# A change to a kernel

A Trainium2 kernel in raw Bass. Each change is traced through the code before it is run; then its result is given, and at the end why.

## The inputs

The reference program's inputs, by name, type and shape:

~~~text
x: float32 [64, 32, 512]
itok_Bx16_0_63: int32 [64, 16]
itok_B_207_1644: int32 [64]
itok_B_0_7: int32 [64]
itok_B_0_23: int32 [64]
itok_B_4_50: int32 [64]
L0_cond_Wq: float32 [4096, 512]
L0_cond_Wk: float32 [1024, 512]
L0_cond_Wv: float32 [1024, 512]
L0_cond_Wo: float32 [512, 4096]
L0_cond_q_norm_w: float32 [128]
L0_cond_k_norm_w: float32 [128]
L0_cond_k_cache: float32 [64, 32, 8, 128]
L0_cond_v_cache: float32 [64, 32, 8, 128]
L1_cond_W: float32 [512, 512]
L1_cond_Wr: float32 [8, 512]
L1_cond_A: float32 [8, 16, 512]
L1_cond_B: float32 [8, 512, 16]
L2_cond_W: float32 [512, 512]
L2_cond_b: float32 [512]
L2_cond_lora_As: float32 [32, 512, 16]
L2_cond_lora_Bs: float32 [32, 16, 512]
L3_cond_A: float32 [64, 512, 16]
L3_cond_B: float32 [64, 16, 512]
~~~

## The kernel

This version passes the check below. Parts that the changes do not touch are left out, as marked.

~~~python
from contextlib import ExitStack
import concourse.bass as bass
from concourse import mybir
from concourse.alu_op_type import AluOpType as ALU
ACT = mybir.ActivationFunctionType
AX = mybir.AxisListType
F32 = mybir.dt.float32
F32R = mybir.dt.float32r
I32 = mybir.dt.int32
U32 = mybir.dt.uint32
P = 128
B, S, D = 64, 32, 512
DC = D // P
TOK = B * S
TB = P // S
NT = TOK // P
HQ, HK, HD = 32, 8, 128
REP = HQ // HK
NPP, PSIZE, PAGES = 16, 32, 64
L = NPP * PSIZE
KEYS = L + S
KC = L // P
ROWS = REP * S
SLICE = 512
NQ, NK, NV = HQ * HD // SLICE, HK * HD // SLICE, HK * HD // SLICE
NSL = NQ + NK + NV
HS = SLICE // HD
HALF = HD // 2
SCALE = float(HD) ** -0.5
RMS_EPS = 1e-6
NEG = -1e30
OWN_KEY = -3.0e9
E, R1 = 8, 16
LANG_BIAS = 5.0
MOE_SCALING = 2.0
R2, LORA_SCALING = 16, 2.0
R3 = 16
TWO_PI_HI, TWO_PI_MID, TWO_PI_LO = 6.28125, 0.0019350051879882812, 3.0199157663446332e-07
ROUND = 12582912.0
PI_IN = 3.1415925
def at_least(engine, sem, value):
    if not (isinstance(value, int) and value <= 0):
        engine.wait_ge(sem, value)
def decoder(nc, x_t, x_rows, w_qkv, wo_t, q_norm_w, k_norm_w, inv_freq, k_pages, v_rows, block_table, seqlens,
            lang, slot2, slot3, w1_t, wr_a_t, b1_rows, w2_t, bias2, a2_rows, b2_rows, b3_rows, a3_rows, out):
    with ExitStack() as whole:
        def sem(name):
            return whole.enter_context(nc.semaphore(name))
        ident = whole.enter_context(nc.sbuf_tensor("ident", [P, P], F32))
        q_dram = nc.dram_tensor("q_spill", (B, HD, HQ * S), F32, kind="Internal").ap()
        k_dram = nc.dram_tensor("k_spill", (B, HD, HK * S), F32, kind="Internal").ap()
        v_dram = nc.dram_tensor("v_spill", (TOK, HK * HD), F32, kind="Internal").ap()
        o_dram = nc.dram_tensor("o_spill", (B, HD, HQ * S), F32, kind="Internal").ap()
        with ExitStack() as ctx:
            def sb(name, shape, dt=F32):
                return ctx.enter_context(nc.sbuf_tensor(name, shape, dt))
            seq_f = sb("seq_f", [P, B])
            pages = sb("pages", [P, B * NPP], I32)
            page_row = sb("page_row", [P, B * KC], I32)
            in_page_i = sb("in_page_i", [P, 1], I32)
            key_index = sb("key_index", [P, KEYS])
# ... lines 62 to 67 left out
def project(nc, sem, ident, seq_f, pages, page_row, in_page_i, key_index, x_t, w_qkv, q_norm_w, k_norm_w, inv_freq,
            block_table, seqlens, q_dram, k_dram, v_dram):
    MM_BANKS = 4
    QUARTER = 4
    PAIRS = NSL // 2
    PS = 2 * NT
    with ExitStack() as ctx:
        def sb(name, shape, dt=F32):
            return ctx.enter_context(nc.sbuf_tensor(name, shape, dt))
# ... lines 77 to 101 left out
        TRIG = NT * HALF
        def trig_view(ap):
            return ap.rearrange("p (t f) -> p t f", f=HALF)
# ... lines 105 to 110 left out
        acc = [ctx.enter_context(nc.psum_tensor(f"acc{i}", [P, SLICE], F32)) for i in range(MM_BANKS)]
        flip = [ctx.enter_context(nc.psum_tensor(f"flip{i}", [P, SLICE], F32)) for i in range(2)]
# ... lines 113 to 128 left out
        summed = sem("summed")
# ... lines 130 to 139 left out
        KIND = ["q"] * (NQ // 2) + ["k"] * (NK // 2) + ["v"] * (NV // 2)
        QKS = (NQ + NK) * NT
        def over_pairs(engine, emit):
            emit(0, "q", None)
            with engine.Fori(1, NQ // 2) as p:
                emit(p, "q", "q")
            for p in range(NQ // 2, PAIRS):
                emit(p, KIND[p], KIND[p - 1])
        with nc.Block() as block:
            @block.sync
            def _(sp):
                sp.dma_start(w_raw[:, 0], w_qkv[0]).then_inc(w_in[0], 16)
                sp.dma_start(x_raw[:, 0], x_t[0]).then_inc(x_in[0], 16)
                sp.dma_start(seq_i[:, :], seqlens.partition_broadcast(P)).then_inc(consts_in, 16)
                sp.dma_start(freq[:, :], inv_freq.partition_broadcast(P)).then_inc(consts_in, 16)
                sp.dma_start(norm_q[:, :], q_norm_w.partition_broadcast(P)).then_inc(consts_in, 16)
                sp.dma_start(norm_k[:, :], k_norm_w.partition_broadcast(P)).then_inc(consts_in, 16)
                sp.dma_start(pages[:, :], block_table.partition_broadcast(P)).then_inc(consts_in, 16)
                sp.dma_start(x_raw[:, 1], x_t[1]).then_inc(x_in[1], 16)
                sp.dma_start(w_raw[:, 1], w_qkv[1]).then_inc(w_in[1], 16)
                for q in range(2, NT // QUARTER):
                    sp.wait_ge(x_split, q - 1)
                    sp.dma_start(x_raw[:, q % 2], x_t[q]).then_inc(x_in[q % 2], 16)
                def emit(p, kind, before):
                    for par in range(2):
                        s = p * 2 + par
                        if kind != "v":
                            sp.wait_ge(w_split, DC * s + DC)
                            sp.dma_start(w_raw[:, par], w_qkv[bass.ds(s + 2, 1)].rearrange("a p c n -> (a p) c n")
                                         if not isinstance(s, int) else w_qkv[s + 2]).then_inc(w_in[par], 16)
                        for g in range(NT // QUARTER):
                            buf = stage[:, g % 2]
                            if kind == "v":
                                sp.wait_ge(staged_v, NT * s - QKS + QUARTER * (g + 1))
                                n = s - NQ - NK
                                dst = v_dram[g * QUARTER * P:(g + 1) * QUARTER * P, n * SLICE:(n + 1) * SLICE]
                                sp.dma_start(dst.rearrange("(t p) n -> p t n", p=P),
                                             buf.rearrange("p (t n) -> p t n", n=SLICE)).then_inc(stored[g % 2], 16)
                            else:
                                sp.wait_ge(staged_qk, NT * s + QUARTER * (g + 1))
                                to, n = (q_dram, s) if kind == "q" else (k_dram, s - NQ)
                                b0 = g * QUARTER * TB
                                dst = to[b0:b0 + QUARTER * TB, :, bass.ds(n * HS * S, HS * S)]
                                sp.dma_start(dst.rearrange("b d n -> d b n"),
                                             buf.rearrange("p (b n) -> p b n", n=HS * S)).then_inc(stored[g % 2], 16)
                over_pairs(sp, emit)
                for i in range(2):
                    sp.wait_ge(stored[i], 16 * NSL * (NT // QUARTER) // 2)
            @block.gpsimd
            def _(pool):
                nc.gpsimd.memset(ident[:, :], 0.0).then_inc(ident_done, 1)
                pool.wait_ge(ident_done, 1)
                nc.gpsimd.affine_select(out=ident[:, :], in_=ident[:, :], compare_op=ALU.not_equal, fill=1.0,
                                        base=0, pattern=[[-1, P]], channel_multiplier=1).then_inc(ident_done, 1)
                pool.wait_ge(ident_done, 2)
                for i in range(TB):
                    nc.gpsimd.iota(in_page_i[PSIZE * i:PSIZE * (i + 1), :], [[0, 1]], base=0, channel_multiplier=1)\
                        .then_inc(iota_done, 1)
                pool.wait_ge(iota_done, TB)
                nc.gpsimd.iota(key_i[:, :], [[1, L]], base=0, channel_multiplier=0).then_inc(iota_done, 1)
                def split(s, par, c):
                    nc.gpsimd.tensor_copy(w_hi[:, par, c], w_raw[:, par, c]).then_inc(w_hi_done, 1)
                    pool.wait_ge(w_hi_done, DC * s + c + 1)
                    nc.gpsimd.tensor_sub(w_lo[:, par, c], w_raw[:, par, c], w_hi[:, par, c].bitcast(F32))\
                        .then_inc(w_split, 1)
                pool.wait_ge(w_in[0], 16)
                for c in range(DC):
                    split(0, 0, c)
                pool.wait_ge(trig_done, 3)
                pool.wait_ge(consts_in, 16 * 5)
                def table(to, trig, w):
                    nc.gpsimd.tensor_mul(to, trig[:, :, :], w.unsqueeze(1).broadcast_to([P, NT, HALF]))\
                        .then_inc(tables_k, 1)
                table(straight["k"][:, :, 0:HALF], cos, norm_k[:, 0:HALF])
                table(straight["k"][:, :, HALF:HD], cos, norm_k[:, HALF:HD])
                table(crossed["k"][:, :, 0:HALF], nsin, norm_k[:, HALF:HD])
                table(crossed["k"][:, :, HALF:HD], sin, norm_k[:, 0:HALF])
                pool.wait_ge(tables_k, 4)
                pool.wait_ge(tables_q, 4)
                def emit(p, kind, before):
                    for j in range(PS):
                        n = p * PS + j
                        par, t = j // NT, j % NT
                        s = p * 2 + par + 1
                        splits = t in (3, 6, 9, 12) and not (kind == "v" and par == 1)
                        if splits and t == 3:
                            pool.wait_ge(w_in[1 - par], 16 * p + 16 if par == 0 else 16 * p + 32)
                            at_least(pool, mm_done, NT * (s - 1))
                        lag = kind if j >= 2 else before
                        if lag in ("q", "k"):
                            m, i = n - 2, j % 2
                            pool.wait_ge(drained, m + 1)
                            at_least(pool, roped_done, m - 1)
                            cr = crossed[lag]
                            for lo, hi in ((0, HALF), (HALF, 0)):
                                last = nc.gpsimd.tensor_mul(
                                    part_c[:, i, :, lo:lo + HALF], normed[:, i, :, hi:hi + HALF],
                                    cr[:, (j - 2) % NT, lo:lo + HALF].unsqueeze(1).broadcast_to([P, HS, HALF]))
                            last.then_inc(crossed_done, 1)
                        if splits:
                            split(s, 1 - par, t // 3 - 1)
                over_pairs(pool, emit)
            @block.scalar
            def _(act):
                for q in range(NT // QUARTER):
                    act.wait_ge(x_in[q % 2], 16 * (q // 2 + 1))
                    cols = slice(q * QUARTER * P, (q + 1) * QUARTER * P)
                    nc.scalar.activation(x_hi[:, :, cols], x_raw[:, q % 2], ACT.Copy).then_inc(x_hi_done, 1)
                    if q == 0:
                        act.wait_ge(angles_done, 1)
                        nc.scalar.activation(sin[:, :, :], reduced[:, :, :], ACT.Sin).then_inc(trig_done, 1)
                        nc.scalar.activation(nsin[:, :, :], reduced[:, :, :], ACT.Sin, scale=-1.0).then_inc(trig_done, 1)
                        act.wait_ge(angles_done, 2)
                        nc.scalar.activation(cos[:, :, :], angle[:, :, :], ACT.Sin).then_inc(trig_done, 1)
                def emit(p, kind, before):
                    for j in range(PS):
                        n = p * PS + j
                        lag, i = (kind if j >= 1 else before), (j - 1) % 2
                        if lag in ("q", "k"):
                            act.wait_ge(summed, n)
                            nc.scalar.activation(rms[:, i], sumsq[:, i], ACT.Sqrt, bias=eps[:, 0:1], scale=1.0 / HD)\
                                .then_inc(rooted, 1)
                        if kind != "v":
                            act.wait_ge(mm_done, n + 1)
                            nc.scalar.activation(squares[:, j % 2], acc[j % MM_BANKS][:, :].rearrange(
                                "p (h d) -> p h d", d=HD), ACT.Square).then_inc(squared, 1)
                        if lag in ("q", "k"):
                            act.wait_ge(rstd_done, n)
                            at_least(act, roped_done, n - 2)
                            for h in range(HS):
                                last = nc.scalar.activation(normed[:, i, h],
                                                            acc[(j - 1) % MM_BANKS][:, h * HD:(h + 1) * HD],
                                                            ACT.Copy, scale=rstd[:, i, h:h + 1])
                            last.then_inc(drained, 1)
                        if kind == "v":
                            act.wait_ge(mm_done, n + 1)
                            t = j % NT
                            if t % QUARTER == 0:
                                g = t // QUARTER
                                s = p * 2 + j // NT
                                act.wait_ge(stored[g % 2], 16 * (s * 2 + g // 2))
                            nc.scalar.activation(stage[:, (t // QUARTER) % 2, (t % QUARTER) * SLICE:(t % QUARTER + 1) * SLICE],
                                                 acc[j % MM_BANKS][:, :], ACT.Copy).then_inc(staged_v, 1)
                over_pairs(act, emit)
            @block.vector
            def _(dve):
                steps = [0]
                def link(ins):
                    steps[0] += 1
                    ins.then_inc(table_step, 1)
                    dve.wait_ge(table_step, steps[0])
# ... lines 291 to 300 left out
                link(nc.vector.tensor_tensor(angle[:, :, :], pos[:, :].unsqueeze(2).broadcast_to([P, NT, HALF]),
                                             freq[:, :].unsqueeze(1).broadcast_to([P, NT, HALF]), ALU.mult))
                def reduce(to, quarter, last):
                    link(nc.vector.tensor_scalar(turns[:, :, :], angle[:, :, :], 1.0 / 6.283185307179586, quarter,
                                                 ALU.mult, ALU.add))
# ... lines 306 to 322 left out
                def lower(q):
                    dve.wait_ge(x_hi_done, q + 1)
                    cols = slice(q * QUARTER * P, (q + 1) * QUARTER * P)
                    nc.vector.tensor_tensor(x_lo[:, :, cols], x_raw[:, q % 2], x_hi[:, :, cols].bitcast(F32),
                                            ALU.subtract).then_inc(x_split, 1)
                lower(0)
                dve.wait_ge(trig_done, 3)
# ... lines 330 to 337 left out
                dve.wait_ge(tables_q, 4)
                def emit(p, kind, before):
                    if kind == "k":
                        dve.wait_ge(tables_k, 4)
                    for j in range(PS):
                        n = p * PS + j
                        if (kind if j >= 1 else before) in ("q", "k"):
                            i = (j - 1) % 2
                            dve.wait_ge(rooted, n)
                            nc.vector.reciprocal(rstd[:, i], rms[:, i]).then_inc(rstd_done, 1)
                        if kind != "v":
                            dve.wait_ge(squared, n + 1)
                            nc.vector.tensor_reduce(sumsq[:, j % 2], squares[:, j % 2], AX.X, ALU.add).then_inc(summed, 1)
                        lag = kind if j >= 2 else before
                        if lag in ("q", "k"):
                            m, i, t = n - 2, j % 2, (j - 2) % NT
                            at_least(dve, roped_done, m)
                            dve.wait_ge(drained, m + 1)
                            nc.vector.tensor_tensor(part_s[:, :, :], normed[:, i],
                                                    straight[lag][:, t].unsqueeze(1).broadcast_to([P, HS, HD]),
                                                    ALU.mult).then_inc(straight_done, 1)
                            dve.wait_ge(straight_done, m + 1)
                            dve.wait_ge(crossed_done, m + 1)
                            at_least(dve, flipped, m - 1)
                            nc.vector.tensor_tensor(roped[:, i], part_s[:, :, :], part_c[:, i], ALU.add)\
                                .then_inc(roped_done, 1)
                        lag = kind if j >= 4 else before
                        if lag in ("q", "k"):
                            m, t = n - 4, (j - 4) % NT
                            dve.wait_ge(flipped, m + 1)
                            g, s2 = t // QUARTER, (p * 2 + (j - 4) // NT) * 2
                            if t % QUARTER == 0:
                                at_least(dve, stored[g % 2], 16 * (s2 + g // 2))
                            to = stage[:, g % 2, (t % QUARTER) * SLICE:(t % QUARTER + 1) * SLICE]
                            nc.vector.tensor_copy(to.rearrange("p (b h s) -> p b h s", h=HS, s=S),
                                                  flip[j % 2][:, :].rearrange("p (h b s) -> p b h s", h=HS, s=S))\
                                .then_inc(staged_qk, 1)
                over_pairs(dve, emit)
            @block.tensor
            def _(pe):
                pe.wait_ge(ident_done, 2)
                def emit(p, kind, before):
                    for j in range(PS):
                        n = p * PS + j
                        par, t = j // NT, j % NT
                        if t == 0:
                            pe.wait_ge(w_split, DC * (p * 2 + par) + DC)
                        if isinstance(p, int) and p == 0 and par == 0 and t % QUARTER == 0:
                            pe.wait_ge(x_split, t // QUARTER + 1)
                        if kind == "v":
                            if j < MM_BANKS:
                                pe.wait_ge(drained, n - MM_BANKS + 1)
                            else:
                                pe.wait_ge(staged_v, j - MM_BANKS + 1)
                        else:
                            at_least(pe, drained, n - MM_BANKS + 1)
                        bank = acc[j % MM_BANKS][:, :]
                        for c in range(DC):
                            toks = slice(t * P, (t + 1) * P)
                            pe.matmul(bank, x_hi[:, c, toks], w_hi[:, par, c], start=c == 0, stop=False)
                            pe.matmul(bank, x_hi[:, c, toks], w_lo[:, par, c], start=False, stop=False)
                            last = pe.matmul(bank, x_lo[:, c, toks], w_hi[:, par, c], start=False, stop=c == DC - 1)
                        last.then_inc(mm_done, 1)
                        lag = kind if j >= 3 else before
                        if lag in ("q", "k"):
                            m, i = n - 3, (j - 3) % 2
                            pe.wait_ge(roped_done, m + 1)
                            at_least(pe, staged_qk, m - 1)
                            for h in range(HS):
                                last = pe.transpose(flip[i][:, h * P:(h + 1) * P], roped[:, i, h], ident[:, :])
                            last.then_inc(flipped, 1)
                over_pairs(pe, emit)
def attend(nc, sem, ident, seq_f, pages, page_row, in_page_i, key_index, k_pages, v_rows, q_dram, k_dram, v_dram, o_dram):
    UNITS = 2 * HK
    PAIRS = B // 2
    SLOTS = NPP + 1
    CUT = 9 * PSIZE
    BANK = 512
    with ExitStack() as ctx:
        def sb(name, shape, dt=F32):
            return ctx.enter_context(nc.sbuf_tensor(name, shape, dt))
        def ps(name, shape):
            return ctx.enter_context(nc.psum_tensor(name, shape, F32))
        q_t = sb("q_t", [P, 2, HK, ROWS])
        k_t = sb("k_t", [P, 2, SLOTS, HK, PSIZE])
        v_c = sb("v_c", [P, 2, KC, HK * HD])
        v_own = sb("v_own", [S, 2, HK * HD])
        v_row = sb("v_row", [P, 2, KC], I32)
        past = sb("past", [P, KEYS])
        mask = sb("mask", [P, 2, KEYS])
        scores = sb("scores", [P, 2, KEYS])
        probs = sb("probs", [P, 2, KEYS])
        neg_max = sb("neg_max", [P, 2])
        row_sum = sb("row_sum", [P, 2])
        inv_sum = sb("inv_sum", [P, 2])
        p_t = sb("p_t", [P, 2, KC, ROWS])
        p_t_own = sb("p_t_own", [S, 2, ROWS])
        o_t = sb("o_t", [P, 2, HK, ROWS])
        s_banks = [ps(f"s_bank{i}", [P, 2 * BANK]) for i in range(2)]
        s_run = [x[:, BANK - CUT:BANK - CUT + KEYS] for x in s_banks]
        pt_a = ps("pt_a", [P, BANK])
        pt_b = ps("pt_b", [P, BANK])
        o_banks = [ps(f"o_bank{i}", [P, BANK]) for i in range(2)]
        qk_in = [sem("qk_in0"), sem("qk_in1")]
        v_in = [sem("v_in0"), sem("v_in1")]
        v_own_in = [sem("v_own_in0"), sem("v_own_in1")]
        v_named = sem("v_named")
        past_done = sem("past_done")
        scored = sem("scored")
        masked_in = sem("mask_built")
        masked = sem("masked")
        weighed = sem("weighed")
        inverted = sem("inverted")
        normed = sem("weights_normed")
        turned = sem("weights_turned")
        pt_a_out = sem("pt_a_out")
        pt_b_out = sem("pt_b_out")
        summed = sem("values_summed")
        o_out = sem("o_out")
        o_stored = [sem("o_stored0"), sem("o_stored1")]
        QK_DMAS = 2 + NPP
        def over_pairs(engine, emit, tail=None):
            emit(0, True)
            with engine.Fori(1, PAIRS) as p:
                emit(p, False)
            if tail:
                tail(PAIRS)
        with nc.Block() as block:
            @block.sync
            def _(sp):
                def store(p, par, b):
                    sp.wait_ge(o_out, b * HK + HK)
                    sp.dma_start(o_dram[bass.ds(b, 1)].rearrange("b d n -> (b d) n"),
                                 o_t[:, par].rearrange("p g n -> p (g n)")).then_inc(o_stored[par], 16)
                def emit(p, first):
                    for par in range(2):
                        b = p * 2 + par
                        at_least(sp, scored, (b - 1) * HK)
                        sp.dma_start(q_t[:, par].rearrange("p g n -> p (g n)"),
                                     q_dram[bass.ds(b, 1)].rearrange("b d n -> (b d) n")).then_inc(qk_in[par], 16)
                        sp.dma_start(k_t[:, par, NPP].rearrange("p g n -> p (g n)"),
                                     k_dram[bass.ds(b, 1)].rearrange("b d n -> (b d) n")).then_inc(qk_in[par], 16)
                        _, page = nc.values_load_multi_w_load_instructions(
                            pages[0:1, bass.ds(b * NPP, NPP)], engines=[mybir.EngineType.SP], min_val=0,
                            max_val=PAGES - 1, skip_runtime_bounds_check_because="the table names pages of the cache")
                        for i in range(NPP):
                            sp.dma_start(k_t[:, par, i].rearrange("p g n -> p (g n)"),
                                         k_pages[bass.ds(page[i], 1)].rearrange("b d n -> (b d) n"))\
                                .then_inc(qk_in[par], 16)
                        at_least(sp, summed, (b - 1) * HK)
                        sp.dma_start(v_own[:, par], v_dram[bass.ds(b * S, S), :]).then_inc(v_own_in[par], 16)
                        if not first:
                            store(p, par, b - 2)
                def tail(p):
                    for par in range(2):
                        store(p, par, p * 2 + par - 2)
                    for par in range(2):
                        sp.wait_ge(o_stored[par], 16 * PAIRS)
                over_pairs(sp, emit, tail)
            @block.gpsimd
            def _(pool):
                def emit(p, first):
                    for par in range(2):
                        b = p * 2 + par
                        at_least(pool, summed, (b - 1) * HK)
                        nc.gpsimd.tensor_add(v_row[:, par], page_row[:, bass.ds(b * KC, KC)],
                                             in_page_i[:, :].broadcast_to([P, KC])).then_inc(v_named, 1)
                        at_least(pool, masked_in, b)
                        pool.wait_ge(v_named, b + 1)
                        nc.gpsimd.tensor_sub(past[:, :], key_index[:, :],
                                             seq_f[:, bass.ds(b, 1)].broadcast_to([P, KEYS])).then_inc(past_done, 1)
                        for c in range(KC):
                            pool.indirect_dma_start(
                                out=v_c[:, par, c], out_offset=None, in_=v_rows[:, :],
                                in_offset=bass.IndirectOffsetOnAxis(ap=v_row[:, par, c:c + 1], axis=0))\
                                .then_inc(v_in[par], 16)
                over_pairs(pool, emit)
            @block.scalar
            def _(act):
                def pt_evacuate(n, i):
                    act.wait_ge(turned, n + 1)
                    at_least(act, summed, n - 1)
                    nc.scalar.activation(p_t[:, i, 2:4].rearrange("p c n -> p (c n)"), pt_b[:, 0:2 * ROWS], ACT.Copy)
                    nc.scalar.activation(p_t_own[:, i], pt_b[0:S, 2 * ROWS:3 * ROWS], ACT.Copy).then_inc(pt_b_out, 1)
                def o_evacuate(n, p, j):
                    par, g = (j // HK) % 2, j % HK
                    act.wait_ge(summed, n + 1)
                    if g == 0:
                        at_least(act, o_stored[par], p * 16)
                    nc.scalar.activation(o_t[:, par, g], o_banks[j % 2][:, 0:ROWS], ACT.Copy).then_inc(o_out, 1)
                def emit(p, first):
                    for j in range(UNITS):
                        n = p * UNITS + j
                        if not (first and j < 2):
                            pt_evacuate(n - 2, j % 2)
                        if not (first and j < 3):
                            o_evacuate(n - 3, p if j >= 3 else p - 1, (j - 3) % UNITS)
                        act.wait_ge(masked, n + 1)
                        at_least(act, turned, n - 1)
                        nc.scalar.activation(probs[:, j % 2], scores[:, j % 2], ACT.Exp, scale=-1.0,
                                             bias=neg_max[:, j % 2:j % 2 + 1],
                                             accum_out=row_sum[:, j % 2:j % 2 + 1]).then_inc(weighed, 1)
                def tail(p):
                    n = p * UNITS
                    for j in range(3):
                        if j < 2:
                            pt_evacuate(n + j - 2, j % 2)
                        o_evacuate(n + j - 3, p - 1, (j - 3) % UNITS)
                over_pairs(act, emit, tail)
            @block.vector
            def _(dve):
                def pt_evacuate(n, i):
                    dve.wait_ge(turned, n + 1)
                    at_least(dve, summed, n - 1)
                    nc.vector.tensor_copy(p_t[:, i, 0:2].rearrange("p c n -> p (c n)"), pt_a[:, 0:2 * ROWS])\
                        .then_inc(pt_a_out, 1)
                def invert(n, i):
                    dve.wait_ge(weighed, n + 1)
                    nc.vector.reciprocal(inv_sum[:, i:i + 1], row_sum[:, i:i + 1]).then_inc(inverted, 1)
                def normalise(n, i):
                    nc.vector.tensor_scalar(probs[:, i], probs[:, i], inv_sum[:, i:i + 1], None, ALU.mult)\
                        .then_inc(normed, 1)
                def emit(p, first):
                    for j in range(UNITS):
                        n = p * UNITS + j
                        par, g, i = j // HK, j % HK, j % 2
                        if not (first and j < 2):
                            pt_evacuate(n - 2, i)
                        if g == 0:
                            b = p * 2 + par
                            dve.wait_ge(past_done, b + 1)
                            nc.vector.tensor_scalar(mask[:, par], past[:, :], 0.0, NEG, ALU.is_ge, ALU.mult)\
                                .then_inc(masked_in, 1)
                            dve.wait_ge(masked_in, b + 1)
                        if not (first and j < 1):
                            invert(n - 1, 1 - i)
                            dve.wait_ge(inverted, n)
                            dve.wait_ge(scored, n + 1)
                            normalise(n - 1, 1 - i)
                        else:
                            dve.wait_ge(scored, n + 1)
                        nc.vector.tensor_tensor_reduce(out=scores[:, i], in0=s_run[i], in1=mask[:, par],
                                                       scale=-SCALE, scalar=3.0e38, op0=ALU.add, op1=ALU.min,
                                                       accum_out=neg_max[:, i:i + 1]).then_inc(masked, 1)
                def tail(p):
                    n = p * UNITS
                    pt_evacuate(n - 2, 0)
                    invert(n - 1, 1)
                    dve.wait_ge(inverted, n)
                    normalise(n - 1, 1)
                    pt_evacuate(n - 1, 1)
                over_pairs(dve, emit, tail)
            @block.tensor
            def _(pe):
                def score(n, p, j):
                    par, g, i = j // HK, j % HK, j % 2
                    if g == 0:
                        pe.wait_ge(qk_in[par], 16 * QK_DMAS * (p + 1))
                    at_least(pe, masked, n - 1)
                    pe.matmul(s_banks[i][:, BANK - CUT:BANK], q_t[:, par, g], k_t[:, par, 0:CUT // PSIZE, g],
                              start=True, stop=True)
                    pe.matmul(s_banks[i][:, BANK:BANK - CUT + KEYS], q_t[:, par, g], k_t[:, par, CUT // PSIZE:, g],
                              start=True, stop=True).then_inc(scored, 1)
                def weigh_values(n, p, j):
                    par, g, i = (j // HK) % 2, j % HK, j % 2
                    if g == 0:
                        pe.wait_ge(v_in[par], 16 * KC * (p + 1))
                        pe.wait_ge(v_own_in[par], 16 * (p + 1))
                    at_least(pe, o_out, n - 1)
                    pe.wait_ge(pt_a_out, n + 1)
                    o_bank = o_banks[i][:, 0:ROWS]
                    for c in range(KC):
                        if c == 2:
                            pe.wait_ge(pt_b_out, n + 1)
                        pe.matmul(o_bank, v_c[:, par, c, g * HD:(g + 1) * HD], p_t[:, i, c], start=c == 0, stop=False)
                    pe.matmul(o_bank, v_own[:, par, g * HD:(g + 1) * HD], p_t_own[:, i], start=False, stop=True)\
                        .then_inc(summed, 1)
                def turn(n, i):
                    pe.wait_ge(normed, n + 1)
                    at_least(pe, pt_a_out, n)
                    at_least(pe, pt_b_out, n)
                    for c in range(KC):
                        pe.transpose((pt_a, pt_b)[c // 2][:, (c % 2) * ROWS:(c % 2 + 1) * ROWS],
                                     probs[:, i, c * P:(c + 1) * P], ident[:, :])
                    pe.transpose(pt_b[0:S, 2 * ROWS:3 * ROWS], probs[:, i, L:KEYS], ident[:, :]).then_inc(turned, 1)
                def emit(p, first):
                    for j in range(UNITS):
                        n = p * UNITS + j
                        score(n, p, j)
                        if not (first and j < 2):
                            weigh_values(n - 2, p if j >= 2 else p - 1, (j - 2) % UNITS)
                        if not (first and j < 1):
                            turn(n - 1, (j - 1) % 2)
                def tail(p):
                    n = p * UNITS
                    weigh_values(n - 2, p - 1, UNITS - 2)
                    turn(n - 1, 1)
                    weigh_values(n - 1, p - 1, UNITS - 1)
                over_pairs(pe, emit, tail)
def finish(nc, sem, ident, o_dram, x_rows, wo_t, lang, slot2, slot3, w1_t, wr_a_t, b1_rows, w2_t, bias2,
           a2_rows, b2_rows, b3_rows, a3_rows, out):
    CH = 8
    NCH = HQ // CH
    ER = E * R1
    LOWS = TB * R2
    GATE_STEPS = 10
    assert R2 == R3
    with ExitStack() as ctx:
        def sb(name, shape, dt=F32):
            return ctx.enter_context(nc.sbuf_tensor(name, shape, dt))
        def ps(name, shape):
            return ctx.enter_context(nc.psum_tensor(name, shape, F32))
# ... lines 650 to 709 left out
        LAYERS = 3
        WO_PIECE = TB * CH * S // D
        WO_PIECES = HQ // WO_PIECE
        with nc.Block() as block:
            @block.sync
            def _(sp):
                for k in range(WO_PIECES):
# ... lines 717 to 719 left out
                    if k == NCH - 1:
                        for i, ids in enumerate((slot2, slot3)):
                            sp.dma_start(slots[0:1, :, i], ids.rearrange("(o t a) -> o t a", o=1, a=TB)).then_inc(slots_in, 16)
                        for a in range(TB):
                            sp.dma_start(lang_i[S * a:S * (a + 1), :], lang[a::TB].partition_broadcast(S),
                                         allow_slow_non_contiguous=True).then_inc(lang_in, 16)
                    if k == NCH:
                        sp.dma_start(w1[:, :, :], w1_t).then_inc(w_small_in, 16)
# ... lines 728 to 739 left out
                def load_x(t):
                    sp.dma_start(x_in[:, :], x_rows[bass.ds(t * P, P), :]).then_inc(x_rows_in, 16)
                def gather(t, i, wait):
                    rows_d, rows_u = (a2_rows, b3_rows)[i], (b2_rows, a3_rows)[i]
# ... lines 744 to 749 left out
                    for a in range(TB):
                        sp.dma_start(down[:, a].rearrange("p c r -> p (c r)"),
                                     rows_d[bass.ds(slot[a], 1)].rearrange("s p n -> (s p) n")).then_inc(down_in[i], 16)
                        sp.dma_start(up[R2 * a:R2 * (a + 1), :],
                                     rows_u[bass.ds(slot[a], 1)].rearrange("s r n -> (s r) n")).then_inc(up_in[i], 16)
                def store(t):
                    sp.wait_ge(x4_done, t + 1)
                    sp.dma_start(out[bass.ds(t * P, P), :], x4[:, :]).then_inc(out_stored, 16)
                for c in range(NCH):
                    load_chunk(0, c)
# ... lines 760 to 782 left out
            @block.gpsimd
            def _(pool):
                nc.gpsimd.iota(expert_i[:, :], [[1, E]], base=0, channel_multiplier=0).then_inc(expert_set, 1)
                for own in (own2, own3):
                    nc.gpsimd.memset(own[:, :, :], 0.0).then_inc(own_set, 1)
                pool.wait_ge(own_set, 2)
                for own, scale in ((own2, LORA_SCALING), (own3, 1.0)):
                    for a in range(TB):
                        nc.gpsimd.memset(own[S * a:S * (a + 1), a, :], scale).then_inc(own_set, 1)
                def add_bias(t):
                    pool.wait_ge(x2_done, t + 1)
                    nc.gpsimd.tensor_add(x2_bias[:, :], x2[:, :], bias[:, :]).then_inc(x2b_done, 1)
                pool.wait_ge(w_small_in, 16 * 5)
                with pool.Fori(0, NT) as t:
                    add_bias(t)
            @block.scalar
            def _(act):
                for k in range(WO_PIECES):
                    act.wait_ge(raw_in[k % NCH], 16 * (k // NCH + 1))
                    nc.scalar.activation(wo_hi[:, k * WO_PIECE:(k + 1) * WO_PIECE, :],
                                         raw[:, k % NCH].rearrange("p (h n) -> p h n", n=D), ACT.Copy).then_inc(wo_hi_done, 1)
                def upper(t, c):
                    k = t * NCH + c
                    act.wait_ge(raw_in[c], 16 * (WO_PIECES // NCH) + 16 * t + 16)
                    at_least(act, chunk_done, k - 1)
                    nc.scalar.activation(o_hi[:, c % 2].rearrange("p h (b s) -> p b h s", s=S),
                                         raw[:, c].rearrange("p (b h s) -> p b h s", b=TB, s=S), ACT.Copy)\
                        .then_inc(o_hi_done, 1)
                def x_turn_out(t, layer):
                    act.wait_ge(x_turned, t * LAYERS + layer + 1)
                    nc.scalar.activation(x_t[:, :, :].rearrange("p c n -> p (c n)"), turn[:, :], ACT.Copy).then_inc(xt_out, 1)
                def low_turn_out(t, layer):
                    rows = ER if layer == 0 else LOWS
                    act.wait_ge(low_turned, t * LAYERS + layer + 1)
                    nc.scalar.activation(low_t[0:rows, :], turn[0:rows, 0:P], ACT.Copy).then_inc(low_out, 1)
                def chain(t, ahead, beyond):
                    if ahead:
                        upper(t + 1, 1)
                    x_turn_out(t, 0)
                    act.wait_ge(gap_done, t + 1)
                    nc.scalar.activation(ratio[:, :], gap[:, :], ACT.Exp).then_inc(ratio_done, 1)
                    low_turn_out(t, 0)
                    if ahead:
                        upper(t + 1, 2)
                    x_turn_out(t, 1)
                    low_turn_out(t, 1)
                    if ahead:
                        upper(t + 1, 3)
                    x_turn_out(t, 2)
                    low_turn_out(t, 2)
                    if beyond:
                        upper(t + 2, 0)
                for c in range(NCH):
                    upper(0, c)
                upper(1, 0)
                with act.Fori(0, NT - 2) as t:
                    chain(t, True, True)
                chain(NT - 2, True, False)
                chain(NT - 1, False, False)
            @block.vector
            def _(dve):
# ... lines 844 to 854 left out
                def lower(t, c):
                    k = t * NCH + c
                    dve.wait_ge(o_hi_done, k + 1)
                    nc.vector.tensor_tensor(o_lo[:, c % 2].rearrange("p h (b s) -> p b h s", s=S),
                                            raw[:, c].rearrange("p (b h s) -> p b h s", b=TB, s=S),
                                            o_hi[:, c % 2].bitcast(F32).rearrange("p h (b s) -> p b h s", s=S),
                                            ALU.subtract).then_inc(o_split, 1)
                def chain(t, ahead, beyond):
                    links = [0]
                    def link(ins):
                        links[0] += 1
                        ins.then_inc(gate_step, 1)
                        dve.wait_ge(gate_step, t * GATE_STEPS + links[0])
# ... lines 868 to 937 left out
                    def fill(n):
                        if ahead:
                            heads(t + 1, at[0], at[0] + n)
                            at[0] += n
# ... lines 942 to 978 left out
def kernel(**inputs):
# ... lines 980 to 983 left out
    def chunked(w):
        return w.T.reshape(DC, P, -1).transpose(1, 0, 2)
# ... lines 986 to 1015 left out
    args = [nc.dram_tensor(f"in_{k}", v.shape, mybir.dt.from_np(v.dtype), kind="ExternalInput").ap()
            for k, v in arrays.items()]
    out = nc.dram_tensor("out_x", (TOK, D), F32, kind="ExternalOutput").ap()
# ... lines 1019 to 1022 left out
~~~

## The check

Each version is built for the chip and then run in the instruction-level simulator with its race detector on. The run must end, and the outputs must be finite and agree with the reference within bounds. A version can fail by a data race, a semaphore race, a deadlock, NaN or inf, wrong values, a read of memory that it has not written, or a refusal by the build. The simulator fills memory that was never written with NaN and refuses most reads of bytes that still belong to an earlier tile.

## Change 1, to the kernel above

~~~diff
--- before.py
+++ after.py
@@ -420,6 +420,10 @@
             return ctx.enter_context(nc.psum_tensor(name, shape, F32))
         q_t = sb("q_t", [P, 2, HK, ROWS])
         k_t = sb("k_t", [P, 2, SLOTS, HK, PSIZE])
+        q_hi = sb("q_hi", [P, HK, ROWS], F32R)
+        q_lo = sb("q_lo", [P, HK, ROWS], F32R)
+        k_hi = sb("k_hi", [P, HK, KEYS], F32R)
+        k_lo = sb("k_lo", [P, HK, KEYS], F32R)
         v_c = sb("v_c", [P, 2, KC, HK * HD])
         v_own = sb("v_own", [S, 2, HK * HD])
         v_row = sb("v_row", [P, 2, KC], I32)
@@ -442,6 +446,8 @@
         v_in = [sem("v_in0"), sem("v_in1")]
         v_own_in = [sem("v_own_in0"), sem("v_own_in1")]
         v_named = sem("v_named")
+        q_hi_done, q_split = sem("q_hi_done"), sem("q_split")
+        k_hi_done, k_split = sem("k_hi_done"), sem("k_split")
         past_done = sem("past_done")
         scored = sem("scored")
         masked_in = sem("mask_built")
@@ -456,62 +462,82 @@
         o_out = sem("o_out")
         o_stored = [sem("o_stored0"), sem("o_stored1")]
         QK_DMAS = 2 + NPP
-        def over_pairs(engine, emit, tail=None):
-            emit(0, True)
-            with engine.Fori(1, PAIRS) as p:
-                emit(p, False)
-            if tail:
-                tail(PAIRS)
+        QH = HK // 2
+        GATHER_AT = 2
+        def over_pairs(engine, emit, tail):
+            emit(0, True, False)
+            with engine.Fori(1, PAIRS - 1) as p:
+                emit(p, False, False)
+            emit(PAIRS - 1, False, True)
+            tail(PAIRS)
         with nc.Block() as block:
             @block.sync
             def _(sp):
-                def store(p, par, b):
+                def load_qk(b, p, par):
+                    at_least(sp, k_split, (b - 1) * HK)
+                    sp.dma_start(q_t[:, par].rearrange("p g n -> p (g n)"),
+                                 q_dram[bass.ds(b, 1)].rearrange("b d n -> (b d) n")).then_inc(qk_in[par], 16)
+                    sp.dma_start(k_t[:, par, NPP].rearrange("p g n -> p (g n)"),
+                                 k_dram[bass.ds(b, 1)].rearrange("b d n -> (b d) n")).then_inc(qk_in[par], 16)
+                    _, page = nc.values_load_multi_w_load_instructions(
+                        pages[0:1, bass.ds(b * NPP, NPP)], engines=[mybir.EngineType.SP], min_val=0,
+                        max_val=PAGES - 1, skip_runtime_bounds_check_because="the table names pages of the cache")
+                    for i in range(NPP):
+                        sp.dma_start(k_t[:, par, i].rearrange("p g n -> p (g n)"),
+                                     k_pages[bass.ds(page[i], 1)].rearrange("b d n -> (b d) n"))\
+                            .then_inc(qk_in[par], 16)
+                def load_v_own(b, par):
+                    at_least(sp, summed, (b - 1) * HK)
+                    sp.dma_start(v_own[:, par], v_dram[bass.ds(b * S, S), :]).then_inc(v_own_in[par], 16)
+                def store(b, par):
                     sp.wait_ge(o_out, b * HK + HK)
                     sp.dma_start(o_dram[bass.ds(b, 1)].rearrange("b d n -> (b d) n"),
                                  o_t[:, par].rearrange("p g n -> p (g n)")).then_inc(o_stored[par], 16)
-                def emit(p, first):
+                def emit(p):
                     for par in range(2):
                         b = p * 2 + par
-                        at_least(sp, scored, (b - 1) * HK)
-                        sp.dma_start(q_t[:, par].rearrange("p g n -> p (g n)"),
-                                     q_dram[bass.ds(b, 1)].rearrange("b d n -> (b d) n")).then_inc(qk_in[par], 16)
-                        sp.dma_start(k_t[:, par, NPP].rearrange("p g n -> p (g n)"),
-                                     k_dram[bass.ds(b, 1)].rearrange("b d n -> (b d) n")).then_inc(qk_in[par], 16)
-                        _, page = nc.values_load_multi_w_load_instructions(
-                            pages[0:1, bass.ds(b * NPP, NPP)], engines=[mybir.EngineType.SP], min_val=0,
-                            max_val=PAGES - 1, skip_runtime_bounds_check_because="the table names pages of the cache")
-                        for i in range(NPP):
-                            sp.dma_start(k_t[:, par, i].rearrange("p g n -> p (g n)"),
-                                         k_pages[bass.ds(page[i], 1)].rearrange("b d n -> (b d) n"))\
-                                .then_inc(qk_in[par], 16)
-                        at_least(sp, summed, (b - 1) * HK)
-                        sp.dma_start(v_own[:, par], v_dram[bass.ds(b * S, S), :]).then_inc(v_own_in[par], 16)
-                        if not first:
-                            store(p, par, b - 2)
-                def tail(p):
-                    for par in range(2):
-                        store(p, par, p * 2 + par - 2)
-                    for par in range(2):
-                        sp.wait_ge(o_stored[par], 16 * PAIRS)
-                over_pairs(sp, emit, tail)
+                        early = isinstance(b, int)
+                        load_qk(b, p, par)
+                        if not (early and b < 1):
+                            load_v_own(b - 1, 1 - par)
+                        if not (early and b < 3):
+                            store(b - 3, 1 - par)
+                emit(0)
+                emit(1)
+                with sp.Fori(2, PAIRS) as p:
+                    emit(p)
+                load_v_own(B - 1, 1)
+                for b in range(B - 3, B):
+                    store(b, b % 2)
+                for par in range(2):
+                    sp.wait_ge(o_stored[par], 16 * PAIRS)
             @block.gpsimd
             def _(pool):
-                def emit(p, first):
-                    for par in range(2):
-                        b = p * 2 + par
-                        at_least(pool, summed, (b - 1) * HK)
-                        nc.gpsimd.tensor_add(v_row[:, par], page_row[:, bass.ds(b * KC, KC)],
-                                             in_page_i[:, :].broadcast_to([P, KC])).then_inc(v_named, 1)
-                        at_least(pool, masked_in, b)
-                        pool.wait_ge(v_named, b + 1)
-                        nc.gpsimd.tensor_sub(past[:, :], key_index[:, :],
-                                             seq_f[:, bass.ds(b, 1)].broadcast_to([P, KEYS])).then_inc(past_done, 1)
-                        for c in range(KC):
-                            pool.indirect_dma_start(
-                                out=v_c[:, par, c], out_offset=None, in_=v_rows[:, :],
-                                in_offset=bass.IndirectOffsetOnAxis(ap=v_row[:, par, c:c + 1], axis=0))\
-                                .then_inc(v_in[par], 16)
-                over_pairs(pool, emit)
+                def gather_values(b, par):
+                    at_least(pool, summed, (b - 1) * HK)
+                    nc.gpsimd.tensor_add(v_row[:, par], page_row[:, bass.ds(b * KC, KC)],
+                                         in_page_i[:, :].broadcast_to([P, KC])).then_inc(v_named, 1)
+                    at_least(pool, masked_in, b)
+                    pool.wait_ge(v_named, b + 1)
+                    nc.gpsimd.tensor_sub(past[:, :], key_index[:, :],
+                                         seq_f[:, bass.ds(b, 1)].broadcast_to([P, KEYS])).then_inc(past_done, 1)
+                    for c in range(KC):
+                        pool.indirect_dma_start(
+                            out=v_c[:, par, c], out_offset=None, in_=v_rows[:, :],
+                            in_offset=bass.IndirectOffsetOnAxis(ap=v_row[:, par, c:c + 1], axis=0))\
+                            .then_inc(v_in[par], 16)
+                def emit(p):
+                    for j in range(UNITS):
+                        par, g = j // HK, j % HK
+                        if g == GATHER_AT:
+                            gather_values(p * 2 + par, par)
+                        pool.wait_ge(k_hi_done, p * UNITS + j + 1)
+                        nc.gpsimd.tensor_sub(k_lo[:, g].rearrange("p (s t) -> p s t", t=PSIZE), k_t[:, par, :, g],
+                                             k_hi[:, g].bitcast(F32).rearrange("p (s t) -> p s t", t=PSIZE))\
+                            .then_inc(k_split, 1)
+                emit(0)
+                with pool.Fori(1, PAIRS) as p:
+                    emit(p)
             @block.scalar
             def _(act):
                 def pt_evacuate(n, i):
@@ -525,7 +551,20 @@
                     if g == 0:
                         at_least(act, o_stored[par], p * 16)
                     nc.scalar.activation(o_t[:, par, g], o_banks[j % 2][:, 0:ROWS], ACT.Copy).then_inc(o_out, 1)
-                def emit(p, first):
+                def split_keys(b, p, par, g):
+                    if g == 0:
+                        act.wait_ge(qk_in[par], 16 * QK_DMAS * (p + 1))
+                    nc.scalar.activation(k_hi[:, g].rearrange("p (s t) -> p s t", t=PSIZE), k_t[:, par, :, g], ACT.Copy)\
+                        .then_inc(k_hi_done, 1)
+                def split_queries(par, h):
+                    heads = slice(h * QH, h * QH + QH)
+                    nc.scalar.activation(q_hi[:, heads], q_t[:, par, heads], ACT.Copy).then_inc(q_hi_done, 1)
+                def emit(p, first, last):
+                    if first:
+                        for g in range(HK):
+                            split_keys(0, 0, 0, g)
+                            if g % QH == 0:
+                                split_queries(0, g // QH)
                     for j in range(UNITS):
                         n = p * UNITS + j
                         if not (first and j < 2):
@@ -537,6 +576,11 @@
                         nc.scalar.activation(probs[:, j % 2], scores[:, j % 2], ACT.Exp, scale=-1.0,
                                              bias=neg_max[:, j % 2:j % 2 + 1],
                                              accum_out=row_sum[:, j % 2:j % 2 + 1]).then_inc(weighed, 1)
+                        par, g = j // HK, j % HK
+                        if not (last and par == 1):
+                            split_keys(p * 2 + par + 1, p + par, 1 - par, g)
+                            if g % QH == QH - 1:
+                                split_queries(1 - par, g // QH)
                 def tail(p):
                     n = p * UNITS
                     for j in range(3):
@@ -557,12 +601,25 @@
                 def normalise(n, i):
                     nc.vector.tensor_scalar(probs[:, i], probs[:, i], inv_sum[:, i:i + 1], None, ALU.mult)\
                         .then_inc(normed, 1)
-                def emit(p, first):
+                def split_queries(b, par, h):
+                    heads = slice(h * QH, h * QH + QH)
+                    dve.wait_ge(q_hi_done, b * 2 + h + 1)
+                    nc.vector.tensor_tensor(q_lo[:, heads], q_t[:, par, heads], q_hi[:, heads].bitcast(F32), ALU.subtract)\
+                        .then_inc(q_split, 1)
+                def emit(p, first, last):
+                    if first:
+                        split_queries(0, 0, 0)
+                        split_queries(0, 0, 1)
                     for j in range(UNITS):
                         n = p * UNITS + j
                         par, g, i = j // HK, j % HK, j % 2
                         if not (first and j < 2):
                             pt_evacuate(n - 2, i)
+                        if g in (QH, 0) and not (first and j == 0) and not (last and j > HK):
+                            if g:
+                                split_queries(p * 2 + par + 1, 1 - par, 0)
+                            else:
+                                split_queries(p * 2 + par, par, 1)
                         if g == 0:
                             b = p * 2 + par
                             dve.wait_ge(past_done, b + 1)
@@ -591,13 +648,15 @@
             def _(pe):
                 def score(n, p, j):
                     par, g, i = j // HK, j % HK, j % 2
-                    if g == 0:
-                        pe.wait_ge(qk_in[par], 16 * QK_DMAS * (p + 1))
+                    if g % QH == 0:
+                        pe.wait_ge(q_split, (p * 2 + par) * 2 + g // QH + 1)
+                    pe.wait_ge(k_split, n + 1)
                     at_least(pe, masked, n - 1)
-                    pe.matmul(s_banks[i][:, BANK - CUT:BANK], q_t[:, par, g], k_t[:, par, 0:CUT // PSIZE, g],
-                              start=True, stop=True)
-                    pe.matmul(s_banks[i][:, BANK:BANK - CUT + KEYS], q_t[:, par, g], k_t[:, par, CUT // PSIZE:, g],
-                              start=True, stop=True).then_inc(scored, 1)
+                    for bank, keys in ((slice(BANK - CUT, BANK), slice(0, CUT)),
+                                       (slice(BANK, BANK - CUT + KEYS), slice(CUT, KEYS))):
+                        for k, (q, kk) in enumerate(((q_hi, k_hi), (q_hi, k_lo), (q_lo, k_hi))):
+                            last = pe.matmul(s_banks[i][:, bank], q[:, g], kk[:, g, keys], start=k == 0, stop=k == 2)
+                    last.then_inc(scored, 1)
                 def weigh_values(n, p, j):
                     par, g, i = (j // HK) % 2, j % HK, j % 2
                     if g == 0:
@@ -620,7 +679,7 @@
                         pe.transpose((pt_a, pt_b)[c // 2][:, (c % 2) * ROWS:(c % 2 + 1) * ROWS],
                                      probs[:, i, c * P:(c + 1) * P], ident[:, :])
                     pe.transpose(pt_b[0:S, 2 * ROWS:3 * ROWS], probs[:, i, L:KEYS], ident[:, :]).then_inc(turned, 1)
-                def emit(p, first):
+                def emit(p, first, last):
                     for j in range(UNITS):
                         n = p * UNITS + j
                         score(n, p, j)
~~~

### Trace

1. Hunks in order.
- Allocation: `q_hi`, `q_lo` ([P, 8, 128] F32R) and `k_hi`, `k_lo` ([P, 8, 544] F32R), each single-buffered; `q_t` and `k_t` keep two slots.
- Semaphores: `q_hi_done`, `q_split`, `k_hi_done`, `k_split` are new.
- `over_pairs` peels the last pair and always calls `tail`.
- SP: `load_qk` waits on `k_split` where the old code waited on `scored`; `load_v_own` runs one batch later, `store` three later.
- Pool: `gather_values` moves to g = 2, and a `k_lo` subtraction is added per unit.
- ACT: `split_keys` and `split_queries` write `k_hi` and `q_hi`.
- DVE: `split_queries` writes `q_lo`.
- PE: `score` waits on `q_split` and `k_split` and runs three matmuls per bank.

2. Space. Per partition the four additions take 4096 + 4096 + 17408 + 17408 = 43008 bytes. The rest of the scope is `q_t` 8192, `k_t` 34816, `v_c` 32768, `v_own` 8192, `o_t` 8192 and about 20 KiB of smaller tensors; with the outer ones the total is near 164 KB. The Trainium skill's SBUF page gives about 208 KiB usable, so it fits.

3. Operands. `k_t[:, par, :, g]` is [P, 17, 32], and `k_hi[:, g]` viewed as `"p (s t) -> p s t"` is 17 x 32 = 544. Key slices 0:288 and 288:544 go to PSUM columns 224:512 and 512:768, each inside one bank. Each bank has one group of three matmuls, `start=k == 0, stop=k == 2`, and the first group ends before the second begins. Pool touches only SBUF. The lo parts read `k_hi` through `bitcast(F32)`, as `w_hi` is read in `project`. Nothing illegal appears.

4. Can ACT overwrite `k_hi[:, g]` while PE or Pool still reads batch b? The write for b+1 follows `act.wait_ge(masked, n + 1)` in unit n = 8b + g. DVE reaches that `masked` only after `dve.wait_ge(scored, n + 1)`, and PE reached that `scored` after `pe.wait_ge(k_split, n + 1)`. Both readers are finished. For b = 0, g = 0 the values are masked 1, scored 1, k_split 1. `k_lo[:, g]` is ordered the same way through `pool.wait_ge(k_hi_done, ...)`.

5. Can `q_hi` or `q_lo` be overwritten early? ACT writes half 0 for b+1 in unit g = 3, after masked 8b+4, so scores 0 to 3 are done. DVE's half 0 comes at g = 4, after its own wait for scored 8b+4. Half 1 is written by ACT after unit g = 7 and by DVE at the next batch's g = 0, after scored 8b+8. DVE's earlier read of `q_hi` precedes `q_split`, which PE awaited before those scores. Closed.

6. Counts. `q_hi_done` gets two per batch: at g = 0 and 4 in the first batch, at g = 3 and 7 afterwards. DVE waits `b * 2 + h + 1`. In the last pair DVE does j = 0, 4 and 8 and skips j = 12, giving `q_split` 128 in all; PE's last wait is 63·2 + 1 + 1 = 128. `qk_in`: `split_keys` uses p + par as occurrence, so for p = 0, par = 1 it waits `qk_in[0]` for 16·18·2, which is batch 2. Right.

7. Does the reordering deadlock? `load_qk(2)` needs `k_split` 8, coming from batch 0 only. `gather_values(1)` waits for `masked_in` 1, which DVE makes in unit 0 from the gather at batch 0. `store(b - 3)` needs `o_out` 8(b-2), produced at ACT unit 8(b-2)+2, while ACT first needs the following batch's load at a later unit. For b = 3, ACT needs batch 2 at unit 8, and that load was already issued. No cycle.

8. Values side: `gather_values(b)` waits `summed` 8(b-1), so batch b-2 in the same slot is consumed; `past` is rewritten after `masked_in` b. `load_v_own(b)` has the same `summed` bound. Both close.

9. Can SP overwrite `k_t[:, par]` early? `at_least(sp, k_split, (b - 1) * HK)` means every Pool subtraction of batches through b-2 is complete, and each followed `k_hi_done`. So ACT's and Pool's reads of that `k_t` slot are over.

10. Does that same wait protect `q_t[:, par]`, which `load_qk` overwrites first? Its readers are ACT, `activation(q_hi[:, heads], q_t[:, par, heads], ...)`, and DVE, `tensor_tensor(q_lo[:, heads], q_t[:, par, heads], ...).then_inc(q_split, 1)`. For b = 2 SP waits only for `k_split` 8. That count is fed by Pool after ACT's `k_hi_done` 8. DVE's two subtractions for batch 0 wait `q_hi_done` 1 and 2 and announce `q_split` 1 and 2. Nobody on the path ACT to Pool to SP waits on `q_split`.

11. Might another SP wait order it? Before `load_qk(2)`, SP ran `load_qk(0)`, `load_qk(1)` and `load_v_own(0, 0)`, whose `summed` bound is -8 and is skipped; no `store` ran. Pool's own wait inside `gather_values(0)` is on `v_named` only. So the DMA into `q_t[:, 0]` has no ordering against DVE's reads of `q_t[:, 0]`.

12. A middle trip is weaker still. For b = 3, `k_split` 16 follows `k_hi` of batch 1, g = 7, issued in ACT unit 7 before `split_queries(1, 1)`. Thus ACT's half-1 read of `q_t[:, 1]` is later on ACT than the increment that frees it, and DVE's half-1 read comes only in unit 8. SP's intervening waits are `summed` 0 and no store. In general, before `load_qk(b)` the preceding bounds are `summed` 8(b-3) and `o_out` 8(b-3), both older than unit 8(b-2) where DVE reads half 1. The old `scored` wait stood after all readers of `q_t`; the new one does not.

13. Ranking. The `q_t` reload against the query splits is unordered on every pass from b = 2, whatever the actual speeds, so a race detector has a pair to report. If the DMA did land early, values would be wrong, but the missing order is met first. No build refusal, uninitialised read or cycle was found. The forecast is a data race on `q_t`.

Verdict before the run: it fails with a data race (chance of passing: 5 in 100).

### Result

The version failed with a data race.

~~~text
RaceCondition: Single-core race (core 0)
WRITE(q_t) without proper synchronization with prior op READ(q_t) which is DVE instruction #836, but this WRITE is only synchronized with DVE instructions through #835. The current op is SDMA packets on HWDGE queue of SP (qSPDynamicHW) engines 0,1,2,3,4,5,6,7,8,9,10,11,12,13,14,15 (#106 on engine 0).
Prior Instruction I-7316 : DVE TensorTensor wait:S[q_hi_done]>=1 out=[dt.float32r@q_lo_set:[[1024, 128], [1, 512]]] in=[dt.float32@q_t_set:[[2048, 128], [1, 512]], dt.float32@q_hi_set:[[1024, 128], [1, 512]]] op=AluOpType.subtract  update:S[q_split]++1
Current Instruction I-5995 :  SP DMACopy wait:S[k_split]>=8 out=[dt.float32@q_t_set:[[2048, 128], [1, 1024]]] in=[dt.float32@q_spill_set+262144:[[1024, 128], [1, 1024]]] queue=qSPDynamicHW mode=Copy oob_is_err=True cce_op=AluOpType.bypass single_packet=False ant_dge_precooked=True  update:S[qk_in0]+=16
~~~

## Trying a fix

Steps 10 to 12 found it: current I-5995 is `load_qk(2)`, waiting `k_split` >= 8; prior I-7316 is DVE's batch 0 half 0 `q_lo` subtraction, announcing `q_split`. `load_qk(b)` must also await `q_split` 2(b-1), which covers both halves and, through `q_hi_done`, ACT's reads.

~~~diff
--- before.py
+++ after.py
@@ -476,4 +476,5 @@
                 def load_qk(b, p, par):
                     at_least(sp, k_split, (b - 1) * HK)
+                    at_least(sp, q_split, (b - 1) * 2)
                     sp.dma_start(q_t[:, par].rearrange("p g n -> p (g n)"),
                                  q_dram[bass.ds(b, 1)].rearrange("b d n -> (b d) n")).then_inc(qk_in[par], 16)
~~~

`q_split` reaches 2(b-1) only after DVE's last read of batch b-2, itself after ACT's `q_hi_done`, so both readers precede the reload. The new risk is a cycle: the count arrives in DVE unit 8(b-2), or the prologue for b = 2, while ACT first needs batch b in unit 8(b-1). No cycle appears, and the bound is skipped for b below 2. A hidden second fault is the remaining doubt. Chance of passing: 92 in 100.

The patched version passed the check.

The run confirms that the added wait removes the race and brings no deadlock in the check; the patched version was not run on a chip. The patch cures the fault. The key DMAs behind the wait do not touch `q_t`, yet wait for `q_split` too; the wait could stand before the query DMA alone, if that came after the key loads.

## Why change 1 failed

A DMA's write needs synchronization with every earlier read of the same bytes by a compute engine; that rule decides the case and comes from the message. Before the change PE alone read `q_t`, and `at_least(sp, scored, (b - 1) * HK)` stood after its reads. A chip could be harmed: the Trainium skill's architecture page calls unsynced concurrent access to the same memory a real hazard.

The trace in hindsight. The forecast of the trace was right. Steps 10 and 11 decided it, and they hold: the earlier SP bounds are 0 or -8 and are skipped. Step 12's later trips also hold by the code: for b = 3, ACT's half-1 read follows the key split behind `k_split` 16, and DVE's comes in unit 8. That race was not reported, since the check stopped at b = 2. The patched version settles the doubts about space, counts and deadlock for the check, as the patch leaves those lines alone and adds one wait. No step rested on left-out lines.

To carry over. When a change moves the reads of a DMA-filled buffer to new engines, list every reader and check that the reload is ordered after each of them, by a wait of its own or through a chain of other waits; here the key split's count said nothing about DVE's read of the queries.
